# A change to a kernel

A Trainium2 kernel in Tile. Each change is traced through the code before it is run; then its result is given, and at the end why.

## The inputs

From the reference program:

~~~python
kernel_name = 'mk_conv_preact_d2_conv_nchw256_27b024'
~~~

The reference program's inputs, by name, type and shape:

~~~text
x: float32 [8, 256, 64, 64]
L0_conv_w1: float32 [32, 256]
L0_conv_b1: float32 [32]
L0_conv_w2: float32 [32, 256]
L0_conv_b2: float32 [32]
L0_conv_w3: float32 [256, 256]
L0_conv_b3: float32 [256]
L0_conv_bn1_g: float32 [320]
L0_conv_bn1_b: float32 [320]
L0_conv_bn1_m: float32 [320]
L0_conv_bn1_v: float32 [320]
L0_conv_cw1: float32 [32, 320]
L0_conv_bn2_g: float32 [32]
L0_conv_bn2_b: float32 [32]
L0_conv_bn2_m: float32 [32]
L0_conv_bn2_v: float32 [32]
L0_conv_cw2: float32 [288, 32]
L0_conv_cb2: float32 [288]
L1_conv_Wq: float32 [256, 256]
L1_conv_bq: float32 [256]
L1_conv_Wk: float32 [256, 256]
L1_conv_bk: float32 [256]
L1_conv_Wv: float32 [256, 256]
L1_conv_bv: float32 [256]
L1_conv_Wp: float32 [64, 2]
L1_conv_bp: float32 [64]
L1_conv_Wfc: float32 [2304, 256]
L1_conv_w1: float32 [256, 1, 3, 3]
L1_conv_w2: float32 [256, 1, 3, 3]
L1_conv_rate1: float32 []
L1_conv_rate2: float32 []
~~~

## The kernel

This version passes the check below.

~~~python
from contextlib import ExitStack
import numpy as np
import concourse.bass as bass
import concourse.tile as tile
from concourse import mybir
from concourse.masks import make_identity
from concourse._compat import with_exitstack
F32 = mybir.dt.float32
BF16 = mybir.dt.bfloat16
AF = mybir.ActivationFunctionType
ALU = mybir.AluOpType
AX = mybir.AxisListType
PSUM = bass.MemoryType.PSUM
DRAM = bass.MemoryType.DRAM
P = 128
C = 256
NCT = C // P
H = W = 64
HW = H * W
R = 8
BAND = R * W
NB = H // R
GN_EPS = 1e-5
BN_EPS = 1e-5
REL = 32
KK = 9
NQR = P // REL
SR = R // NQR
SHARE = C // REL
PIECE = SR * W
RUN = (SR - 1) * (W + 2) + W
TG = 3
HP = W + 2
HR = R + 2
HEADS = 4
HD = C // HEADS
KA = 7
PAD = KA // 2
WP = W + 2 * PAD
TQ = 8
NT = W // TQ
NQ = TQ * TQ
RP = R + 2 * PAD
KW = TQ + 2 * PAD
NKEY = KW * KW
CHUNK = R * KW
NPROB = 2 * CHUNK
NEG = -1.0e30
AHEAD = NB + 4
AHEAD0 = AHEAD + NB + 1
STEPS = NCT * NT // 2
TAPS_AT = (1, 3, 5), (0, 2, 4)
PRODUCTS_AT = ((1, 2, 7), (1, 2, 5), (1, 2, 7)), ((7, 14, 10), (9, 17, 13), (12, 20, 16))
CB3, CBQ, CBK, CBP, CWP0, CWP1, CW1, CW2, CBV = 0, 1, 2, 3, 4, 5, 6, 15, 24
NCHAN = 25
PG, PB, PM, PV, PB21, PG2, PB2, PM2, PV2, PCB2 = 0, 3, 6, 9, 12, 13, 14, 15, 16, 17
NPAR = 26
RLOC, RR1, RR2 = 0, WP, WP + 1
NROW = WP + 2
def taps(first, last, i, j):
    r0, r1 = max(first, 1 - i), min(last, H + 1 - i)
    return r0, r1, max(0, 1 - j), min(W, W + 1 - j)
@with_exitstack
def conv_layers_kernel(ctx: ExitStack, tc: tile.TileContext, ins: dict, out: bass.AP):
    nc = tc.nc
    x_in = ins["x"]
    B = x_in.shape[0]
    const = ctx.enter_context(tc.tile_pool(name="const", bufs=1))
    def x_tile(use, b, i):
        bufs = {"xs": 1, "xc": 2, "xr": 2}[use]
        return w0.tile([P, NCT, BAND], F32, tag=use, name=f"{use}_{b}_{i}", bufs=bufs)
    def load_x(b, i, use, t=None):
        t = x_tile(use, b, i) if t is None else t
        nc.sync.dma_start(
            out=t, in_=x_in[b].rearrange("(t p) n -> p t n", p=P)[:, :, i * BAND : (i + 1) * BAND]
        )
        return t
    late = []
    def load(name, shape, src=None, now=True):
        t = const.tile(shape, F32, name=f"c_{name}")
        late.append(lambda: nc.scalar.dma_start(out=t, in_=ins[name] if src is None else src))
        if now:
            late.pop()()
        return t
    gmat = load("gmat", [P, P])
    par = load("par", [P, NPAR])
    chan = load("chan", [P, NCT, NCHAN], ins["chan"].rearrange("(t p) n -> p t n", p=P))
    rowp = load("rowp", [P, NROW], ins["rowp"].partition_broadcast(P))
    w12 = load("w12", [P, NCT, 2 * REL], ins["w12"].rearrange("(t p) n -> p t n", p=P))
    w3 = load("w3", [P, NCT, C], ins["w3"].rearrange("(t p) n -> p t n", p=P))
    c1 = load("c1", [P, 3, REL])
    gq = load("gq", [P, P])
    gc = load("gc", [P, NCT, P])
    c2 = load("c2", [P, KK, P], now=False)
    wq = load("wq", [P, NCT, C], ins["wq"].rearrange("(t p) n -> p t n", p=P), now=False)
    wk = load("wk", [P, NCT, C], ins["wk"].rearrange("(t p) n -> p t n", p=P), now=False)
    wv = load("wv", [P, NCT, C], ins["wv"].rearrange("(t p) n -> p t n", p=P), now=False)
    wfc_in = ins["wfc"].rearrange("(t p) k n -> p t k n", p=P)
    wfc = load("wfc", [P, NCT, KK - 1, C], wfc_in[:, :, : KK - 1], now=False)
    ident = const.tile([P, P], F32, name="ident")
    make_identity(nc, ident)
    mask = load("mask", [P, NKEY], now=False)
    probs = [const.tile([P, 2, NPROB], F32, name=f"prob_{i}") for i in range(3)]
    x3n = [const.tile([P, R, HP], F32, name=f"x3n_{ct}") for ct in range(NCT)]
    h2n = [const.tile([P, SR, HP], F32, name=f"h2n_{i}") for i in range(2)]
    for t in probs + x3n + h2n:
        nc.gpsimd.memset(t, 0.0)
    def rstd_(out_, var, eps):
        nc.vector.tensor_scalar(out_, var, eps, None, ALU.add)
        nc.scalar.activation(out_, out_, AF.Sqrt)
        nc.vector.reciprocal(out_, out_)
    bn1s = const.tile([P, 3], F32, name="bn1s")
    bn1b = const.tile([P, 3], F32, name="bn1b")
    bn2s = const.tile([P, 1], F32, name="bn2s")
    bn2b = const.tile([P, 1], F32, name="bn2b")
    for s, t, g, b_, m, v, n, p in (
        (bn1s, bn1b, PG, PB, PM, PV, 3, P),
        (bn2s, bn2b, PG2, PB2, PM2, PV2, 1, P),
    ):
        rstd_(s, par[:p, v : v + n], BN_EPS)
        nc.vector.tensor_mul(s, s, par[:p, g : g + n])
        nc.vector.tensor_mul(t, s, par[:p, m : m + n])
        nc.vector.tensor_sub(t, par[:p, b_ : b_ + n], t)
    bq = const.tile([P, NCT], F32, name="bq")
    for ct in range(NCT):
        nc.vector.tensor_scalar(bq[:, ct : ct + 1], chan[:, ct, CBQ : CBQ + 1], HD**-0.5, None, ALU.mult)
    rate1, rate2 = rowp[:, RR1 : RR1 + 1], rowp[:, RR2 : RR2 + 1]
    bv = const.tile([P, NCT], F32, name="bv")
    for ct in range(NCT):
        nc.vector.tensor_mul(bv[:, ct : ct + 1], chan[:, ct, CBV : CBV + 1], rate1)
    loc = rowp[:, RLOC : RLOC + WP]
    pecol = const.tile([P, W], F32, name="pecol")
    perow = const.tile([P, WP], F32, name="perow")
    nc.vector.tensor_scalar(
        pecol, loc[:, PAD : PAD + W], chan[:, 0, CWP0 : CWP0 + 1], chan[:, 0, CBP : CBP + 1], ALU.mult, ALU.add
    )
    nc.vector.tensor_scalar(perow, loc, chan[:, 0, CWP1 : CWP1 + 1], None, ALU.mult)
    stat = ctx.enter_context(tc.tile_pool(name="stat", bufs=2))
    w0 = ctx.enter_context(tc.tile_pool(name="l0", bufs=2))
    w1 = ctx.enter_context(tc.tile_pool(name="l1", bufs=2))
    ps = ctx.enter_context(tc.tile_pool(name="ps", bufs=1, space=PSUM))
    dram = ctx.enter_context(tc.tile_pool(name="dram", bufs=3 * NB, space=DRAM))
    def layer1_loads():
        last = w1.tile([P, NCT, 1, C], F32, tag="rec", name="last", bufs=1)
        for f in late:
            f()
        nc.scalar.dma_start(out=last, in_=wfc_in[:, :, KK - 1 :])
        def first():
            nc.vector.tensor_scalar(wv, wv, rate1, None, ALU.mult)
        def difference(kt):
            nc.vector.tensor_sub(wfc[:, kt], wfc[:, kt], last[:, kt].to_broadcast([P, KK - 1, C]))
        return [first, lambda: difference(0), lambda: difference(1)]
    class Image:
        def __init__(self):
            self.x2, self.x3, self.x3q, self.xg, self.xc, self.x1 = {}, {}, {}, {}, {}, {}
            self.yp, self.vc, self.vt, self.xr, self.pe = {}, {}, {}, {}, {}
            self.qb, self.kb, self.hid, self.sums = {}, {}, {}, {}
    images = [Image() for b in range(B)]
    place, later = [0], []
    def after(n, f):
        later.append((place[0] + n, f))
    def advance():
        place[0] += 1
        ready = [f for p, f in later if p <= place[0]]
        later[:] = [d for d in later if d[0] > place[0]]
        for f in ready:
            f()
    def gn_affine(sts, means, name, done):
        n = len(sts)
        mv = stat.tile([P, n, 2], F32, name=f"mv_{name}", tag=f"mv{n}")
        for ct, st in enumerate(sts):
            nc.vector.bn_aggr(mv[:, ct, :], st)
        mean, var = mv[:, :, 0], mv[:, :, 1]
        gm, d, sc, bi = (stat.tile([P, n], F32, name=f"{v}_{name}", tag=f"{v}{n}") for v in ("gm", "d", "sc", "bi"))
        def group_means(v, k):
            pg = ps.tile([P, n], F32, name=f"pg_{name}_{k}", tag="gen", bufs=5)
            nc.tensor.matmul(pg, means, v, start=True, stop=True)
            return pg
        def a1():
            pg = group_means(mean, 0)
            after(2, lambda: a2(pg))
        def a2(pg):
            nc.vector.tensor_copy(gm, pg)
            for ct in range(n):
                c = slice(ct, ct + 1)
                nc.vector.tensor_scalar(d[:, c], pg[:, c], mean[:, c], None, ALU.subtract)
                nc.vector.tensor_scalar(d[:, c], d[:, c], d[:, c], var[:, c], ALU.mult, ALU.add)
            after(5, a3)
        def a3():
            pg = group_means(d, 1)
            after(2, lambda: a4(pg))
        def a4(pg):
            nc.vector.tensor_scalar(sc, pg, GN_EPS, None, ALU.add)
            after(2, a5)
        def a5():
            nc.scalar.activation(sc, sc, AF.Sqrt)
            after(4, a6)
        def a6():
            nc.vector.reciprocal(sc, sc)
            for ct in range(n):
                c = slice(ct, ct + 1)
                nc.vector.tensor_scalar(bi[:, c], gm[:, c], sc[:, c], -1.0, ALU.mult, ALU.mult)
            done(sc, bi)
        after(3, a1)
    def first_stats(b, i, use="xs", t=None, n=9):
        im = images[b]
        if i == 0:
            im.st0 = stat.tile([P, NCT, NB, 6], F32, tag="st", name=f"st0_{b}")
        x = load_x(b, i, use, t)
        def take():
            for ct in range(NCT):
                nc.vector.bn_stats(im.st0[:, ct, i, :], x[:, ct, :])
        after(n, take)
        return x
    def scaled_weights(b):
        im = images[b]
        def scale(sc, bi):
            im.w12s = w0.tile([P, NCT, 2 * REL], F32, tag="w12s", name=f"w12s_{b}", bufs=1)
            im.w3s = w0.tile([P, NCT, C], F32, tag="w3s", name=f"w3s_{b}", bufs=1)
            for kt in range(NCT):
                nc.vector.tensor_scalar(im.w12s[:, kt], w12[:, kt], sc[:, kt : kt + 1], None, ALU.mult)
                nc.vector.tensor_scalar(im.w3s[:, kt], w3[:, kt], sc[:, kt : kt + 1], None, ALU.mult)
            after(5, lambda: through(bi))
        def through(bi):
            pb = ps.tile([P, 1 + NCT], F32, tag="gen", name=f"pb_{b}", bufs=5)
            for m, to, w in ((0, 0, w12), (0, 64, w12), (1, 0, w3[:, :, :P]), (2, 0, w3[:, :, P:])):
                for kt in range(NCT):
                    nc.tensor.matmul(
                        pb[to : to + w.shape[2], m : m + 1], w[:, kt], bi[:, kt : kt + 1],
                        start=(kt == 0), stop=(kt == NCT - 1),
                    )
            after(2, lambda: biases(pb))
        def biases(pb):
            im.bias = w0.tile([P, 1 + NCT], F32, tag="bias", name=f"bias_{b}")
            nc.vector.tensor_add(im.bias[:, 0:1], pb[:, 0:1], par[:, PB21 : PB21 + 1])
            for ct in range(NCT):
                nc.vector.tensor_add(
                    im.bias[:, 1 + ct : 2 + ct], pb[:, 1 + ct : 2 + ct], chan[:, ct, CB3 : CB3 + 1]
                )
        gn_affine([im.st0[:, ct] for ct in range(NCT)], gmat, f"a{b}", scale)
    def small_maps(b, i):
        im = images[b]
        p12 = ps.tile([P, R // 2, W], F32, tag="gen", name=f"p12_{b}_{i}", bufs=5)
        for kt in range(NCT):
            for u in range(2):
                nc.tensor.matmul(
                    p12[64 * u : 64 * u + 64], im.w12s[:, kt, :],
                    im.xc[i][:, kt, u * BAND // 2 : (u + 1) * BAND // 2],
                    start=(kt == 0), stop=(kt == NCT - 1),
                )
        return lambda: write_maps(b, i, p12)
    def write_maps(b, i, p12):
        im = images[b]
        t = im.x2[i] = w0.tile([P, HR, W], F32, tag="x2", name=f"x2_{b}_{i}", bufs=2)
        bias = im.bias
        for u in range(2):
            r, o = u * R // 2, 64 * u
            for q, (dst, src) in enumerate(((1, 0), (0, 0), (0, 1))):
                n = W - (q != 1)
                nc.scalar.activation(
                    t[32 * q : 32 * q + 32, r + 1 : r + 1 + R // 2, dst : dst + n],
                    p12[o : o + 32, :, src : src + n], AF.Identity, bias=bias[o : o + 32, 0:1],
                )
            nc.scalar.activation(
                t[96:128, r : r + R // 2, :], p12[o + 32 : o + 64], AF.Identity, bias=bias[o + 32 : o + 64, 0:1]
            )
        nc.gpsimd.tensor_copy(t[0:32, 1 : 1 + R, 0:1], t[0:32, 1 : 1 + R, 2:3])
        nc.gpsimd.tensor_copy(t[64:96, 1 : 1 + R, W - 1 : W], t[64:96, 1 : 1 + R, W - 3 : W - 2])
        if i == 0:
            nc.gpsimd.tensor_copy(t[0:96, 0, :], t[0:96, 2, :])
        else:
            nc.gpsimd.tensor_copy(t[0:96, 0, :], im.x2[i - 1][0:96, R, :])
            nc.gpsimd.tensor_copy(im.x2[i - 1][0:96, R + 1, :], t[0:96, 1, :])
        if i == NB - 1:
            nc.gpsimd.tensor_copy(t[0:96, R + 1, :], t[0:96, R - 1, :])
    def value_maps(b, i, mt):
        im = images[b]
        if mt == 0:
            im.x3[i] = dram.tile([C, R, HP], F32, tag="x3", name=f"x3_{b}_{i}")
        p3 = ps.tile([P, BAND], F32, tag="gen", name=f"p3_{b}_{i}_{mt}", bufs=5)
        for kt in range(NCT):
            nc.tensor.matmul(
                p3, im.w3s[:, kt, mt * P : (mt + 1) * P], im.xc[i][:, kt, :],
                start=(kt == 0), stop=(kt == NCT - 1),
            )
        p3 = p3.rearrange("p (r c) -> p r c", r=R)
        nc.scalar.activation(x3n[mt][:, :, 1 : 1 + W], p3, AF.Identity, bias=im.bias[:, 1 + mt : 2 + mt])
        nc.sync.dma_start(out=im.x3[i][mt * P : (mt + 1) * P], in_=x3n[mt])
    def pieces(v, q):
        return v.rearrange("(g s) n -> g s n", s=SHARE)[:, :, q * PIECE : (q + 1) * PIECE]
    def values_by_group(b, i):
        im = images[b]
        t = im.x3q[i] = w0.tile([P, SHARE, SR + 2, HP], F32, tag="x3q", name=f"x3q_{b}_{i}", bufs=2)
        x3 = {j: im.x3[j].rearrange("(g s) r c -> g s r c", s=SHARE) for j in range(max(i - 1, 0), min(i + 2, NB))}
        for q in range(NQR):
            d = t[q * REL : (q + 1) * REL]
            lo, hi = max(q * SR - 1, 0), min(q * SR + SR + 1, R)
            nc.sync.dma_start(out=d[:, :, lo - q * SR + 1 : hi - q * SR + 1], in_=x3[i][:, :, lo:hi])
            if q == 0 and i == 0:
                nc.gpsimd.memset(d[:, :, 0], 0.0)
            elif q == 0:
                nc.sync.dma_start(out=d[:, :, 0], in_=x3[i - 1][:, :, R - 1])
            if q == NQR - 1 and i == NB - 1:
                nc.gpsimd.memset(d[:, :, SR + 1], 0.0)
            elif q == NQR - 1:
                nc.sync.dma_start(out=d[:, :, SR + 1], in_=x3[i + 1][:, :, 0])
    def x_by_group(b, i, alone):
        tag, pool = ("ex", w1) if alone else ("xg", w0)
        t = pool.tile([P, SHARE, SR, W], F32, tag=tag, name=f"xg_{b}_{i}", bufs=3 if alone else 2)
        images[b].xg[i] = t
        for q in range(NQR):
            nc.sync.dma_start(
                out=t[q * REL : (q + 1) * REL].rearrange("p s r c -> p s (r c)"), in_=pieces(x_in[b][:, i * BAND : (i + 1) * BAND], q)
            )
    def hidden_maps(b, i, at):
        im = images[b]
        hids = []
        def hidden(t):
            n = P if t == 0 else 96
            hid = w0.tile([P, R, W], F32, tag="hid", name=f"hid_{b}_{i}_{t}", bufs=2)
            nc.scalar.activation(
                hid[:n], im.x2[i][:n, t : t + R, :], AF.Relu, bias=bn1b[:n, t : t + 1], scale=bn1s[:n, t : t + 1]
            )
            hids.append(hid)
        def conv(first, last):
            if first == 0:
                im.ph = ps.tile([P, SR, W], F32, tag="gen", name=f"ph_{b}_{i}", bufs=5)
            for t in range(first, last):
                n = P if t == 0 else 96
                for q in range(NQR):
                    nc.tensor.matmul(
                        im.ph[q * REL : (q + 1) * REL], c1[:n, t], hids[t][:n, q * SR : (q + 1) * SR],
                        start=(t == 0), stop=(t == 2),
                    )
        def relu():
            nc.scalar.activation(h2n[i % 2][:, :, :W], im.ph, AF.Relu, bias=bn2b, scale=bn2s)
        hidden(0)
        for n, f in zip(at, (lambda: hidden(1), lambda: conv(0, 2), lambda: hidden(2), lambda: conv(2, 3), relu)):
            after(n, f)
    def tap_weights(b, i, u, alone, at):
        im = images[b]
        pw = ps.tile([P, TG, SR * HP], F32, tag="gen", name=f"pw_{b}_{i}_{u}", bufs=5)
        for j in range(TG):
            nc.tensor.matmul(
                pw[:, j], c2[:, TG * u + j], h2n[i % 2].rearrange("p r c -> p (r c)"), start=True, stop=True
            )
        def product(j):
            k = TG * u + j
            if alone and j == TG - 1:
                prod = w1.tile([P, NCT, RP, W], F32, tag="yp", name=f"prod_{b}_{i}_{k}", bufs=3)
                prod = prod.rearrange("p t r c -> p (t r c)")[:, : SHARE * SR * HP]
                prod = prod.rearrange("p (s n) -> p s n", s=SHARE)
            else:
                prod = w0.tile([P, SHARE, SR * HP], F32, tag="prod", name=f"prod_{b}_{i}_{k}", bufs=2)
            at = k // 3 * HP + k % 3
            nc.vector.scalar_tensor_tensor(
                prod[:, :, :RUN], pw[:, j, :RUN].unsqueeze(1).to_broadcast([P, SHARE, RUN]),
                par[:, PCB2 + k : PCB2 + k + 1],
                im.x3q[i].rearrange("p s r c -> p s (r c)")[:, :, at : at + RUN], ALU.add, ALU.mult,
            )
            if alone and j == TG - 1:
                after(9, lambda: gather(prod))
            else:
                nc.gpsimd.tensor_add(im.xg[i], im.xg[i], rows(prod))
            if k == KK - 2 + (not alone):
                if alone:
                    after(13, combine)
                after(14 if alone else 7, take)
        def rows(v):
            return v.rearrange("p s (r c) -> p s r c", c=HP)[..., :W]
        def gather(prod):
            if u == 0:
                im.part = score_tile(f"sum_{b}_{i}").rearrange("p t (s r c) -> p t s r c", r=SR, c=W)
            for t in range(2):
                nc.tensor.matmul(
                    im.part[:, t], ident, rows(prod)[:, t * SHARE // 2 : (t + 1) * SHARE // 2],
                    start=(u == 0), stop=(u == KK // TG - 1),
                )
        def combine():
            x = im.xg[i].rearrange("p s r c -> p (s r c)")
            nc.vector.tensor_add(x, im.part.rearrange("p t s r c -> p (t s r c)"), x)
        def take():
            x = im.xg[i]
            if i == 0:
                im.st1 = stat.tile([P, 2 * NB, 6], F32, tag="st1", name=f"st1_{b}")
            for t in range(2):
                v = x[:, t * SHARE // 2 : (t + 1) * SHARE // 2].rearrange("p s r c -> p (s r c)")
                nc.vector.bn_stats(im.st1[:, 2 * i + t, :], v)
            t = im.x1[i] = dram.tile([C, BAND], F32, tag="x1", name=f"x1_{b}_{i}")
            for q in range(NQR):
                v = x[q * REL : (q + 1) * REL].rearrange("p s r c -> p s (r c)")
                nc.sync.dma_start(out=pieces(t, q), in_=v)
        for j, n in enumerate(at):
            after(n, lambda j=j: product(j))
    def norm_rows(b):
        im = images[b]
        def keep(sc, bi):
            both = stat.tile([P, 2], F32, name=f"both_{b}", tag="both")
            nc.vector.tensor_copy(both[:, 0:1], sc)
            nc.vector.tensor_copy(both[:, 1:2], bi)
            after(3, lambda: by_channel(both))
        def by_channel(both):
            pg = ps.tile([P, NCT, 2], F32, tag="gen", name=f"pgc_{b}", bufs=5)
            for ct in range(NCT):
                nc.tensor.matmul(pg[:, ct], gc[:, ct], both, start=True, stop=True)
            after(2, lambda: take(pg))
        def take(pg):
            im.aff = stat.tile([P, NCT, 2], F32, name=f"aff_{b}", tag="aff")
            nc.vector.tensor_copy(im.aff, pg)
        gn_affine([im.st1], gq, f"b{b}", keep)
    def load_rows(b, i):
        im = images[b]
        yp = im.yp[i] = w1.tile([P, NCT, RP, W], F32, tag="yp", name=f"yp_{b}_{i}", bufs=3)
        x1 = {j: im.x1[j].rearrange("(t p) (r c) -> p t r c", p=P, r=R) for j in range(max(i - 1, 0), min(i + 2, NB))}
        for ct in range(NCT):
            nc.sync.dma_start(out=yp[:, ct, PAD : PAD + R], in_=x1[i][:, ct])
            if i:
                nc.sync.dma_start(out=yp[:, ct, :PAD], in_=x1[i - 1][:, ct, R - PAD :])
            if i < NB - 1:
                nc.sync.dma_start(out=yp[:, ct, PAD + R :], in_=x1[i + 1][:, ct, :PAD])
    def normalise(b, i, ct):
        im = images[b]
        v = im.yp[i][:, ct, PAD if i == 0 else 0 : PAD + R if i == NB - 1 else RP]
        nc.scalar.activation(v, v, AF.Identity, bias=im.aff[:, ct, 1:2], scale=im.aff[:, ct, 0:1])
    def strided(v, at, *dims):
        return bass.AP(v.tensor, v.offset + at, [v.ap[0], *dims])
    def values(b, j, ct):
        im = images[b]
        vc = im.vc[j, ct] = w1.tile([P, NT, CHUNK], F32, tag="vc", name=f"vc_{b}_{j}_{ct}")
        pv = ps.tile([P, R, W], F32, tag="gen", name=f"pv_{b}_{j}_{ct}", bufs=5)
        yp, first, nr = im.yp[min(j, NB - 1)], 0, R
        if j == 0:
            first, nr = PAD, R - PAD
        if j == NB:
            first, nr = R - 1, PAD + 1
        for kt in range(NCT):
            nc.tensor.matmul(
                pv[:, :nr], wv[:, kt, ct * P : (ct + 1) * P], yp[:, kt, first : first + nr],
                start=(kt == 0), stop=(kt == NCT - 1),
            )
        def windows(to, at, n):
            src, dst, a, z = (W, n), (KW, n), at * W, to * KW
            nc.scalar.copy(
                strided(vc, z + CHUNK, (CHUNK, NT - 2), dst, (1, KW)),
                strided(pv, a + TQ - PAD, (TQ, NT - 2), src, (1, KW)),
            )
            far, m = (NT - 1) * CHUNK, KW - PAD
            nc.scalar.copy(
                strided(vc, z + PAD, (far - PAD, 2), dst, (1, m)), strided(pv, a, (W - m, 2), src, (1, m))
            )
            for d in range(1, PAD + 1):
                nc.scalar.copy(
                    strided(vc, z + PAD - d, (far + m - 1 - PAD + 2 * d, 2), dst),
                    strided(pv, a + d, (W - 1 - 2 * d, 2), src),
                )
        def reflect(to, at):
            nc.scalar.copy(vc[:, :, to * KW : (to + 1) * KW], vc[:, :, at * KW : (at + 1) * KW])
        if j == NB:
            windows(0, 1, PAD)
            windows(2 * PAD - 1, 0, 1)
            for d in range(1, PAD):
                reflect(PAD - 1 + d, PAD - 1 - d)
        elif j:
            windows(0, 0, R)
        else:
            windows(PAD, 0, R - PAD)
            for d in range(1, PAD + 1):
                reflect(PAD - d, PAD + d)
    def value_tile(b, j, u):
        im = images[b]
        n = min(R, WP - j * R) * KW
        pvt = ps.tile([CHUNK, 2, C], F32, tag="gen", name=f"pvt_{b}_{j}_{u}", bufs=5)
        for g in range(2):
            for ct in range(NCT):
                nc.tensor.transpose(pvt[:n, g, ct * P : (ct + 1) * P], im.vc[j, ct][:, 2 * u + g, :n], ident)
        vt = im.vt[j, u] = w1.tile([CHUNK, 2, C], F32, tag="vt", name=f"vt_{b}_{j}_{u}", bufs=9)
        nc.scalar.copy(vt[:n], pvt[:n])
    def new_keys(i):
        return 2 * PAD if i else PAD, PAD + R if i == NB - 1 else KW
    def position(b, i):
        first, last = new_keys(i)
        n, a = last - first, i * R + first
        pe = images[b].pe[i] = w1.tile([P, KW - PAD, W], F32, tag="pe", name=f"pe_{b}_{i}", bufs=1)
        nc.gpsimd.tensor_add(
            pe[:, :n],
            pecol.unsqueeze(1).to_broadcast([P, n, W]),
            perow[:, a : a + n].unsqueeze(2).to_broadcast([P, n, W]),
        )
    def queries(b, i, ct):
        im = images[b]
        nm = f"{b}_{i}_{ct}"
        kb = im.kb[i, ct] = w1.tile([P, KW, WP], F32, tag="kb", name=f"kb_{nm}", bufs=3)
        if i:
            nc.gpsimd.tensor_copy(kb[:, : 2 * PAD], im.kb[i - 1, ct][:, R:])
        qb = im.qb[i, ct] = w1.tile([P, NT, TQ, TQ], F32, tag="qb", name=f"qb_{nm}")
        pq = ps.tile([P, R, W], F32, tag="gen", name=f"pq_{nm}", bufs=5)
        for kt in range(NCT):
            nc.tensor.matmul(
                pq, wq[:, kt, ct * P : (ct + 1) * P], im.yp[i][:, kt, PAD : PAD + R],
                start=(kt == 0), stop=(kt == NCT - 1),
            )
        nc.scalar.activation(
            qb.rearrange("p t r c -> p r t c"), pq.rearrange("p r (t c) -> p r t c", c=TQ),
            AF.Identity, bias=bq[:, ct : ct + 1], scale=HD**-0.5,
        )
    def keys(b, i, ct):
        im = images[b]
        first, last = new_keys(i)
        kb, pe = im.kb[i, ct], im.pe[i]
        bk = chan[:, ct, CBK : CBK + 1]
        pieces = []
        for a in range(first, last, R):
            n = min(R, last - a)
            pk = ps.tile([P, R, W], F32, tag="gen", name=f"pk_{b}_{i}_{ct}_{a}", bufs=5)
            for kt in range(NCT):
                nc.tensor.matmul(
                    pk[:, :n], wk[:, kt, ct * P : (ct + 1) * P], im.yp[i][:, kt, a : a + n],
                    start=(kt == 0), stop=(kt == NCT - 1),
                )
            pieces.append((a, n, pk))
        def finish():
            for a, n, pk in pieces:
                nc.vector.scalar_tensor_tensor(
                    kb[:, a : a + n, PAD : PAD + W], pk[:, :n], bk, pe[:, a - first : a - first + n],
                    ALU.add, ALU.add,
                )
                for d in range(1, PAD + 1):
                    src = (W, n), (W - 1 - 2 * d, 2)
                    nc.vector.scalar_tensor_tensor(
                        strided(kb, a * WP + PAD - d, (WP, n), (W - 1 + 2 * d, 2)), strided(pk, d, *src), bk,
                        strided(pe, (a - first) * W + d, *src), ALU.add, ALU.add,
                    )
            if i in (0, NB - 1):
                after(2, reflect)
        def reflect():
            for d in range(1, PAD + 1):
                to, at = (PAD - d, PAD + d) if i == 0 else (last - 1 + d, last - 1 - d)
                nc.scalar.copy(kb[:, to], kb[:, at])
        return finish
    half = [slice(0, HD), slice(HD, P)]
    turn = [0]
    def score_tile(nm):
        return ps.tile([P, 2, 512], F32, tag="sco", name=f"sco_{nm}")
    def scores(b, i, ct, m, sco):
        im = images[b]
        qb, kb = im.qb[i, ct], im.kb[i, ct]
        nm = f"{b}_{i}_{ct}_{m}"
        for t in range(2):
            for h in range(2):
                c0 = (2 * m + t) * TQ
                nc.tensor.matmul(
                    sco[half[t], h, :NKEY], qb[half[h], 2 * m + t].rearrange("p r c -> p (r c)"),
                    kb[half[h], :, c0 : c0 + KW], start=True, stop=True,
                )
        prob = probs[turn[0] % len(probs)]
        turn[0] += 1
        nmax = w1.tile([P, 2], F32, tag="nmax", name=f"nmax_{nm}", bufs=4)
        for h in range(2):
            nc.vector.tensor_tensor_reduce(
                prob[:, h, :NKEY], sco[:, h, :NKEY], mask, -1.0, 3.0e38, ALU.add, ALU.min, nmax[:, h : h + 1]
            )
        return prob, nmax
    def exponentials(nm, prob, nmax):
        tot = w1.tile([P, 2], F32, tag="tot", name=f"tot_{nm}", bufs=4)
        for h in range(2):
            nc.scalar.activation(
                prob[:, h, :NKEY], prob[:, h, :NKEY], AF.Exp, bias=nmax[:, h : h + 1], scale=-1.0,
                accum_out=tot[:, h : h + 1],
            )
        return tot
    def probabilities(prob, tot):
        nc.vector.reciprocal(tot, tot)
        for h in range(2):
            nc.scalar.activation(prob[:, h, :NKEY], prob[:, h, :NKEY], AF.Copy, scale=tot[:, h : h + 1])
    def transposed(nm, prob):
        ptp = ps.tile([CHUNK, 2, 2, P], F32, tag="gen", name=f"ptp_{nm}", bufs=5)
        for h in range(2):
            for ch in range(2):
                nc.tensor.transpose(ptp[:, h, ch], prob[:, h, ch * CHUNK : (ch + 1) * CHUNK], ident)
        pt = w1.tile([CHUNK, 2, 2, P], F32, tag="pt", name=f"pt_{nm}")
        nc.scalar.copy(pt, ptp)
        return pt
    def weighted_values(b, i, ct, m, pt, sco):
        im = images[b]
        po = sco[:, 0, 256 : 256 + 2 * NQ].rearrange("p (r c) -> p r c", r=R)
        for t in range(2):
            for ch in range(2):
                n = min(R, WP - (i + ch) * R) * KW
                for h in range(2):
                    nc.tensor.matmul(
                        po[half[h], :, t * TQ : (t + 1) * TQ],
                        im.vt[i + ch, m][:n, t, (2 * ct + h) * HD : (2 * ct + h + 1) * HD],
                        pt[:n, h, ch, t * NQ : (t + 1) * NQ],
                        start=(ch == 0), stop=(ch == 1),
                    )
        return po
    def add_values(b, i, ct, m, po):
        x = images[b].xr[i][:, ct].rearrange("p (r c) -> p r c", r=R)[:, :, 2 * m * TQ : 2 * (m + 1) * TQ]
        nc.vector.scalar_tensor_tensor(x, po, bv[:, ct : ct + 1], x, ALU.add, ALU.add)
    def depthwise_begin(b, i, ct):
        im = images[b]
        r0 = i * R
        nm = f"{b}_{i}_{ct}"
        yp = im.yp[i]
        lo, hi = (r0 + 1 if i else 0), min(r0 + R + 1, H)
        hid = im.hid[i, ct] = w1.tile([P, R + 2, W], F32, tag="hid1", name=f"hid1_{nm}", bufs=3)
        if i:
            nc.scalar.copy(hid[:, 0:2], im.hid[i - 1, ct][:, R : R + 2])
        for ra0, rb0 in ((lo, lo + 1), (lo + 1, hi)) if i == 0 else ((lo, hi),):
            acc = ps.tile([P, R, W], F32, tag="acc", name=f"acc1_{nm}_{ra0}")
            nc.scalar.activation(
                acc[:, : rb0 - ra0], yp[:, ct, PAD + ra0 - r0 : PAD + rb0 - r0], AF.Copy,
                scale=chan[:, ct, CW1 + 4 : CW1 + 5],
            )
            def tap(k, acc=acc, ra0=ra0, rb0=rb0):
                ra, rb, ca, cb = taps(ra0, rb0, k // 3, k % 3)
                o = acc[:, ra - ra0 : rb - ra0, ca:cb]
                dr, dc = k // 3 - 1 + PAD - r0, k % 3 - 1
                nc.vector.scalar_tensor_tensor(
                    o, yp[:, ct, ra + dr : rb + dr, ca + dc : cb + dc],
                    chan[:, ct, CW1 + k : CW1 + k + 1], o, ALU.mult, ALU.add,
                )
            def relu(acc=acc, ra0=ra0, rb0=rb0):
                nc.scalar.activation(hid[:, ra0 - r0 + 1 : rb0 - r0 + 1, :], acc[:, : rb0 - ra0], AF.Relu)
            ks = [k for k in range(KK) if k != 4 and taps(ra0, rb0, k // 3, k % 3)[0] < taps(ra0, rb0, k // 3, k % 3)[1]]
            if rb0 < hi:
                for k in ks:
                    tap(k)
                relu()
        return [lambda k=k: tap(k) for k in ks], relu
    def depthwise_middle(b, i, ct):
        r0 = i * R
        hid = images[b].hid[i, ct]
        acc = ps.tile([P, R, W], F32, tag="acc", name=f"acc2_{b}_{i}_{ct}")
        nc.scalar.activation(acc, hid[:, 1 : R + 1, :], AF.Copy, scale=chan[:, ct, CW2 + 4 : CW2 + 5])
        def tap(k):
            ra, rb, ca, cb = taps(r0, r0 + R, k // 3, k % 3)
            o = acc[:, ra - r0 : rb - r0, ca:cb]
            dr, dc = k // 3 - r0, k % 3 - 1
            nc.vector.scalar_tensor_tensor(
                o, hid[:, ra + dr : rb + dr, ca + dc : cb + dc],
                chan[:, ct, CW2 + k : CW2 + k + 1], o, ALU.mult, ALU.add,
            )
        return [lambda k=k: tap(k) for k in range(KK) if k != 4], acc
    def depthwise_end(b, i, ct, acc):
        oc = w1.tile([P, BAND], F32, tag="oc", name=f"oc_{b}_{i}_{ct}")
        nc.scalar.activation(oc, acc.rearrange("p r c -> p (r c)"), AF.Copy, scale=rate2)
        return oc
    def branch_weights(b, i, ct, m, j, ex):
        pf = ps.tile([P, R, W], F32, tag="gen", name=f"pf_{b}_{i}_{ct}_{m}_{j}", bufs=5)
        for kt in range(NCT):
            nc.tensor.matmul(
                pf, wfc[:, kt, 2 * m + j, ct * P : (ct + 1) * P],
                images[b].yp[i][:, kt, PAD : PAD + R],
                start=(kt == 0), stop=(kt == NCT - 1),
            )
        nc.scalar.activation(ex[:, j].rearrange("p (r c) -> p r c", r=R), pf, AF.Exp)
    def dynamic_sum(b, i, ct, ex, oc):
        tot = ex[:, 1]
        xr = images[b].xr[i]
        engine = nc.vector if (b, i, ct) == (B - 1, NB - 1, NCT - 1) else nc.gpsimd
        engine.tensor_add(tot, tot, ex[:, 0])
        rec = w1.tile([P, BAND], F32, tag="rec", name=f"rec_{b}_{i}_{ct}", bufs=1)
        n = BAND // 2
        def quotient():
            nc.vector.tensor_scalar(tot, tot, 1.0, 1.0e37, ALU.add, ALU.min)
            nc.vector.reciprocal(rec[:, :n], tot[:, :n])
            after(3, second)
        def second():
            nc.vector.reciprocal(rec[:, n:], tot[:, n:])
            after(2, weigh)
        def weigh():
            engine.tensor_mul(tot, tot, rec)
            engine.tensor_mul(oc, oc, tot)
            engine.tensor_add(xr[:, ct], xr[:, ct], oc)
            if ct == NCT - 1:
                after(6, store)
        def store():
            nc.sync.dma_start(
                out=out[b].rearrange("(t p) n -> p t n", p=P)[:, :, i * BAND : (i + 1) * BAND], in_=xr
            )
        after(5, quotient)
    def beside(g, s):
        b, i = divmod(g, NB)
        bn, inx = divmod(g + 1, NB)
        mid, end = [], []
        early = i in (0, NB - 1)
        if g >= 0:
            if s == 2 - early:
                mid.append(lambda: queries(b, i, 1))
            if s == 3 - early:
                mid.append(lambda: keys(b, i, 1))
        early = inx in (0, NB - 1)
        if 0 <= g + 1 < B * NB:
            if s == 5 - early:
                mid.append(lambda: position(bn, inx))
            if s == 6 - early:
                mid.append(lambda: queries(bn, inx, 0))
            if s == 7 - early:
                mid.append(lambda: keys(bn, inx, 0))
        if g >= 0 and i < NB - 1:
            if s in (4, 5):
                mid.append(lambda: values(b, i + 2, s - 4))
            if s in (6, 7):
                end.append(lambda: value_tile(b, i + 2, s - 6))
        if g > 0 and i and s in (0, 1):
            mid.append(lambda: value_tile(b, i + 1, s + 2))
        if i == NB - 1 and 0 <= b + 1 < B:
            if s in (4, 5):
                mid.append(lambda: values(b + 1, 0, s - 4))
            if s in (6, 7):
                end.append(lambda: value_tile(b + 1, 0, 2 * s - 12))
                end.append(lambda: value_tile(b + 1, 0, 2 * s - 11))
        if g >= 0 and i == 0:
            if s == 0:
                mid += [lambda: values(b, 1, 0), lambda: values(b, 1, 1)]
                end.append(lambda: value_tile(b, 1, 0))
            if s in (1, 2):
                mid.append(lambda: value_tile(b, 1, 2 * s - 1))
            if s == 1:
                end.append(lambda: value_tile(b, 1, 2))
        nxt = [(b, i + 2, 0)] if g >= 0 and i + 2 < NB else []
        if i == NB - 1 and 0 <= b + 1 < B:
            nxt = [(b + 1, 0, 0), (b + 1, 1, 1)]
        for bb, ii, d in nxt:
            if s == d:
                end.append(lambda bb=bb, ii=ii: load_rows(bb, ii))
            if s in (d + 1, d + 2):
                end.append(lambda bb=bb, ii=ii, d=d: normalise(bb, ii, s - d - 1))
        alone = g < 0
        if 0 <= g + AHEAD < B * NB:
            bq_, iq = divmod(g + AHEAD, NB)
            if alone and s == 0:
                mid.append(lambda: small_maps(bq_, iq)())
            if s == (2 if alone else 0):
                (mid if alone else end).append(lambda: value_maps(bq_, iq, 0))
            if s == (3 if alone else 1):
                mid.append(lambda: value_maps(bq_, iq, 1))
        if 0 <= g + AHEAD - 1 < B * NB and s == (2 if alone else 1):
            at = (3, 7, 8, 12, 16) if alone else (5, 13, 14, 19, 21)
            end.append(lambda: hidden_maps(*divmod(g + AHEAD - 1, NB), at))
        if 0 <= g + AHEAD - 2 < B * NB and s in TAPS_AT[alone]:
            u = TAPS_AT[alone].index(s)
            end.append(
                lambda: tap_weights(*divmod(g + AHEAD - 2, NB), u, g < -1, PRODUCTS_AT[g < -1][u])
            )
        return mid, end
    def steer(g, s):
        b, i = divmod(g, NB)
        if s == (2 if g >= 0 else 3) and i == NB - 2 and 0 <= b + 1 < B:
            norm_rows(b + 1)
        n = g + AHEAD + 1
        if s == 2 and n % NB == 0 and 0 < n < B * NB:
            scaled_weights(n // NB)
        if s == (3 if g < -1 else 7) and g + AHEAD0 < B * NB:
            first_stats(*divmod(g + AHEAD0, NB), n=40 if g < -1 else 9)
        if s == 5 and 0 <= g + 1 < B * NB:
            bn, inx = divmod(g + 1, NB)
            xr = images[bn].xr[inx] = x_tile("xr", bn, inx)
            nc.sync.dma_start(out=xr, in_=images[bn].x1[inx].rearrange("(t p) n -> p t n", p=P))
        if s == (0 if g < 0 else 4) and 0 <= g + 1 + AHEAD < B * NB:
            bn, inx = divmod(g + 1 + AHEAD, NB)
            if inx not in images[bn].xc:
                images[bn].xc[inx] = load_x(bn, inx, "xc")
        if s == 5 and 0 <= g - 1 + AHEAD < B * NB:
            values_by_group(*divmod(g - 1 + AHEAD, NB))
        if s == 4 and 0 <= g - 1 + AHEAD < B * NB:
            x_by_group(*divmod(g - 1 + AHEAD, NB), g < -2)
    with tc.manual_schedule():
        for i, use in enumerate(("xc", "xc", "xr", "xr", "xs", None, None, None)):
            t = None
            if use is None:
                t = w1.tile([P, NCT, RP, W], F32, tag="yp", name=f"x_{i}", bufs=3)
                t = t.rearrange("p t r c -> p t (r c)")[:, :, :BAND]
            x = first_stats(0, i, use, t)
            if use == "xc":
                images[0].xc[i] = x
            advance()
        for r in range(NB, AHEAD0 - AHEAD):
            first_stats(*divmod(r, NB))
        for _ in range(10):
            advance()
        scaled_weights(0)
        for _ in range(32):
            advance()
        for n, f in enumerate(layer1_loads()):
            after(4 * STEPS * (3 + n), f)
        pending, before, conv = [], None, None
        for g in range(-AHEAD, B * NB):
            b, i = divmod(g, NB)
            for s in range(STEPS):
                ct, m = divmod(s, NT // 2)
                mid, end = beside(g, s)
                steer(g, s)
                if g >= 0:
                    if s == 0 and g + AHEAD < B * NB:
                        mid.append(small_maps(*divmod(g + AHEAD, NB)))
                    nm = f"{b}_{i}_{ct}_{m}"
                    sco = score_tile(nm)
                    weighted = [(a, weighted_values(*a, pt, sco)) for a, pt in pending]
                    prob, nmax = scores(b, i, ct, m, sco)
                    for a, po in weighted:
                        add_values(*a, po)
                    pending = [] if before is None else [(before[:-1], transposed(nm, before[-1]))]
                    tot = exponentials(nm, prob, nmax)
                advance()
                if g >= 0:
                    ex, exb = w1.tile([P, 2, BAND], F32, tag="ex", name=f"ex_{nm}", bufs=3), ex if m else None
                    branch_weights(b, i, ct, m, 0, ex)
                    if m in (0, 2):
                        todo = list(conv[0])
                    for _ in range(2):
                        todo.pop(0)()
                advance()
                if g >= 0:
                    probabilities(prob, tot)
                rest = [f() for f in mid]
                advance()
                for f in rest:
                    if f:
                        f()
                if g >= 0:
                    for _ in range(2 if m % 2 == 0 else len(todo)):
                        todo.pop(0)()
                    before = (b, i, ct, m, prob)
                advance()
                if g >= 0:
                    branch_weights(b, i, ct, m, 1, ex)
                    if exb is not None:
                        after(4, lambda ex=ex, exb=exb: nc.gpsimd.tensor_add(ex, ex, exb))
                    if m == 1:
                        conv[1]()
                        conv = depthwise_middle(b, i, ct)
                    if m == NT // 2 - 1:
                        oc = depthwise_end(b, i, ct, conv[1])
                        after(4, lambda a=(b, i, ct, ex, oc): dynamic_sum(*a))
                if s % 4 == 3 and 0 <= (g * NCT + ct + 1) < B * NB * NCT:
                    gn, cn = divmod(g * NCT + ct + 1, NCT)
                    conv = depthwise_begin(*divmod(gn, NB), cn)
                advance()
                for f in end:
                    f()
                advance()
        for last in (before, None):
            sco = score_tile(f"end{last is None}")
            weighted = [(a, weighted_values(*a, pt, sco)) for a, pt in pending]
            for a, po in weighted:
                add_values(*a, po)
            pending = [] if last is None else [(last[:-1], transposed("end", last[-1]))]
        for _ in range(40):
            advance()
def _layout(inputs):
    a = {k.replace("L0_conv_", "a_").replace("L1_conv_", "b_"): np.asarray(v) for k, v in inputs.items()}
    f = np.float32
    arr = {"x": a["x"].reshape(a["x"].shape[0], C, HW)}
    arr["w12"] = np.concatenate([a["a_w2"].T, a["a_w1"].T], axis=1)
    arr["w3"] = a["a_w3"].T
    def branch(v):
        o = np.zeros((P, 3) + v.shape[1:], f)
        u = v[REL:].reshape((REL, 3, 3) + v.shape[1:])
        o[:96] = np.moveaxis(u, 2, 0).reshape((96, 3) + v.shape[1:])
        o[96:, 0] = v[:REL]
        return o
    arr["c1"] = branch(a["a_cw1"].T)
    quarter = np.tile(np.eye(REL, dtype=f) / NQR, (NQR, 1))
    arr["gq"] = np.tile(quarter, (1, NQR))
    arr["gc"] = np.repeat(quarter, SHARE, axis=1).reshape(P, NCT, P)
    par = np.zeros((P, NPAR), f)
    for at, n in ((PG, "g"), (PB, "b"), (PM, "m"), (PV, "v")):
        par[:, at : at + 3] = branch(a[f"a_bn1_{n}"])
    par[:, PB21] = np.concatenate([a["a_b2"], a["a_b1"]] * 2)
    for at, n in ((PG2, "g"), (PB2, "b"), (PM2, "m"), (PV2, "v")):
        par[:, at] = np.tile(a[f"a_bn2_{n}"], NQR)
    par[:, PCB2 : PCB2 + KK] = np.tile(a["a_cb2"].reshape(REL, KK), (NQR, 1))
    arr["par"] = par
    c2 = a["a_cw2"].reshape(REL, KK, REL).transpose(2, 1, 0)
    arr["c2"] = np.zeros((P, KK, P), f)
    for q in range(NQR):
        arr["c2"][q * REL : (q + 1) * REL, :, q * REL : (q + 1) * REL] = c2
    chan = np.zeros((C, NCHAN), f)
    chan[:, CB3] = a["a_b3"]
    chan[:, CBQ] = a["b_bq"]
    chan[:, CBK] = a["b_bk"]
    chan[:, CBV] = a["b_bv"]
    chan[:, CBP] = np.tile(a["b_bp"], HEADS)
    chan[:, CWP0 : CWP0 + 2] = np.tile(a["b_Wp"], (HEADS, 1))
    chan[:, CW1 : CW1 + KK] = a["b_w1"].reshape(C, KK)
    chan[:, CW2 : CW2 + KK] = a["b_w2"].reshape(C, KK)
    arr["chan"] = chan
    arr["wq"], arr["wk"], arr["wv"] = a["b_Wq"].T, a["b_Wk"].T, a["b_Wv"].T
    arr["wfc"] = a["b_Wfc"].reshape(C, KK, C)[:, [0, 1, 2, 3, 5, 6, 7, 8, 4]].transpose(2, 1, 0)
    loc = np.pad(np.linspace(-1.0, 1.0, W, dtype=f), PAD, mode="reflect")
    arr["rowp"] = np.concatenate(
        [loc, a["b_rate1"].reshape(1), a["b_rate2"].reshape(1)]
    )
    arr["gmat"] = np.kron(np.eye(P // 8, dtype=f), np.full((8, 8), 0.125, f))
    q, k = np.arange(NQ), np.arange(NKEY)
    dr = k[None] // KW - q[:, None] // TQ
    dc = k[None] % KW - q[:, None] % TQ
    inside = (dr >= 0) & (dr < KA) & (dc >= 0) & (dc < KA)
    arr["mask"] = np.tile(np.where(inside, 0.0, NEG).astype(f), (2, 1))
    return {n: np.ascontiguousarray(v) for n, v in arr.items()}
def kernel(**inputs):
    import concourse.bacc as bacc
    from concourse.bass_utils import run_bass_kernel_spmd
    arrays = _layout(inputs)
    nc = bacc.Bacc("TRN2", target_bir_lowering=False, num_devices=1)
    aps = {
        n: nc.dram_tensor(f"in_{n}", a.shape, mybir.dt.from_np(a.dtype), kind="ExternalInput").ap()
        for n, a in arrays.items()
    }
    shape = arrays["x"].shape
    out = nc.dram_tensor("out_x", shape, F32, kind="ExternalOutput").ap()
    with tile.TileContext(nc) as tc:
        conv_layers_kernel(tc, aps, out)
    r = run_bass_kernel_spmd(nc, [{f"in_{n}": a for n, a in arrays.items()}], core_ids=[0])
    return r.results[0]["out_x"].reshape(shape[0], C, H, W)
~~~

## The check

Each version is built for the chip and then run in the instruction-level simulator with its race detector on. The run must end, and the outputs must be finite and agree with the reference within bounds. A version can fail by a data race, a semaphore race, a deadlock, NaN or inf, wrong values, a read of memory that it has not written, or a refusal by the build. The simulator fills memory that was never written with NaN and refuses most reads of bytes that still belong to an earlier tile. Tile gives a tile its slot at its first write; tiles of one tag take their slots in the order in which the code first writes them, while other ready work may be reordered; a deadlock over slots is found when the kernel is built.

## Change 1, to the kernel above

~~~diff
--- before.py
+++ after.py
@@ -690,9 +690,9 @@
                 mid.append(lambda: queries(b, i, 1))
             if s == 3 - early:
                 mid.append(lambda: keys(b, i, 1))
-        early = inx in (0, NB - 1)
+        early = 4 if g == -1 else inx in (0, NB - 1)
         if 0 <= g + 1 < B * NB:
-            if s == 5 - early:
+            if s == 5 - early and g >= 0:
                 mid.append(lambda: position(bn, inx))
             if s == 6 - early:
                 mid.append(lambda: queries(bn, inx, 0))
@@ -706,11 +706,12 @@
         if g > 0 and i and s in (0, 1):
             mid.append(lambda: value_tile(b, i + 1, s + 2))
         if i == NB - 1 and 0 <= b + 1 < B:
-            if s in (4, 5):
-                mid.append(lambda: values(b + 1, 0, s - 4))
-            if s in (6, 7):
-                end.append(lambda: value_tile(b + 1, 0, 2 * s - 12))
-                end.append(lambda: value_tile(b + 1, 0, 2 * s - 11))
+            lead = 1 if g < 0 else 0
+            if s in (4 - lead, 5 - lead):
+                mid.append(lambda: values(b + 1, 0, s + lead - 4))
+            if s in (6 - lead, 7 - lead):
+                end.append(lambda: value_tile(b + 1, 0, 2 * (s + lead) - 12))
+                end.append(lambda: value_tile(b + 1, 0, 2 * (s + lead) - 11))
         if g >= 0 and i == 0:
             if s == 0:
                 mid += [lambda: values(b, 1, 0), lambda: values(b, 1, 1)]
@@ -722,10 +723,12 @@
         nxt = [(b, i + 2, 0)] if g >= 0 and i + 2 < NB else []
         if i == NB - 1 and 0 <= b + 1 < B:
             nxt = [(b + 1, 0, 0), (b + 1, 1, 1)]
+        if g == -2 and s in (5, 7):
+            end.append(lambda: load_rows(0, (s - 5) // 2))
         for bb, ii, d in nxt:
-            if s == d:
+            if s == d and g >= 0:
                 end.append(lambda bb=bb, ii=ii: load_rows(bb, ii))
-            if s in (d + 1, d + 2):
+            if s in (d + 1, d + 2) and (bb, ii) != (0, 0):
                 end.append(lambda bb=bb, ii=ii, d=d: normalise(bb, ii, s - d - 1))
         alone = g < 0
         if 0 <= g + AHEAD < B * NB:
@@ -739,16 +742,21 @@
         if 0 <= g + AHEAD - 1 < B * NB and s == (2 if alone else 1):
             at = (3, 7, 8, 12, 16) if alone else (5, 13, 14, 19, 21)
             end.append(lambda: hidden_maps(*divmod(g + AHEAD - 1, NB), at))
-        if 0 <= g + AHEAD - 2 < B * NB and s in TAPS_AT[alone]:
-            u = TAPS_AT[alone].index(s)
-            end.append(
-                lambda: tap_weights(*divmod(g + AHEAD - 2, NB), u, g < -1, PRODUCTS_AT[g < -1][u])
-            )
+        for gg in (g - 1, g):
+            own = s + STEPS * (g - gg) - {-1: 4, 0: 2}.get(gg, 0)
+            if 0 <= gg + AHEAD - 2 < B * NB and own in TAPS_AT[gg < -1]:
+                u = TAPS_AT[gg < -1].index(own)
+                end.append(
+                    lambda gg=gg, u=u: tap_weights(*divmod(gg + AHEAD - 2, NB), u, gg < -1, PRODUCTS_AT[gg < -1][u])
+                )
         return mid, end
     def steer(g, s):
         b, i = divmod(g, NB)
         if s == (2 if g >= 0 else 3) and i == NB - 2 and 0 <= b + 1 < B:
             norm_rows(b + 1)
+        if (g, s) == (-1, 0):
+            for ct in range(NCT):
+                normalise(0, 0, ct)
         n = g + AHEAD + 1
         if s == 2 and n % NB == 0 and 0 < n < B * NB:
             scaled_weights(n // NB)
@@ -785,6 +793,7 @@
             advance()
         for n, f in enumerate(layer1_loads()):
             after(4 * STEPS * (3 + n), f)
+        position(0, 0)
         pending, before, conv = [], None, None
         for g in range(-AHEAD, B * NB):
             b, i = divmod(g, NB)
~~~

### Trace

**1. Hunks, in order.**
- `beside`, first hunk: at g = -1 `early` is 4, so `queries(0,0,0)` goes to s = 2 and `keys(0,0,0)` to s = 3. `position` needs g >= 0. Tags kb, qb, gen, pe.
- Second hunk: `lead` moves `values(0,0,·)` and its `value_tile` calls one step earlier at g = -1. Tags vc, vt, gen.
- Third hunk: `load_rows(0,0)` and `load_rows(0,1)` move to g = -2, s = 5 and 7. The in-loop `normalise(0,0,·)` is dropped. Tag yp.
- Fourth hunk: `tap_weights` of gg = -1 is delayed 4 steps and that of gg = 0 by 2. Touches gen, prod, h2n, x3q, xg, x1.
- `steer`: `normalise(0,0,ct)` at (-1, 0).
- Main: `position(0, 0)` before the loop, tag pe with one buffer.

**2. The clock.** STEPS = 2*8//2 = 8 and AHEAD = 8+4 = 12. One step of the main loop calls `advance()` six times: after the exponentials, after `branch_weights`, after `mid`, after `rest`, after the depthwise part and after `end`. Write s.k for the k-th. `steer` runs before s.1; `end` runs between s.5 and s.6. `range(NB, AHEAD0 - AHEAD)` is range(8, 9), and `first_stats(*divmod(8, 8))` indexes `images[1]`, so B is at least 2 and bands 8 to 15 exist.

**3. pe and the first queries.** Is pe written before it is read? `position(0, 0)` uses `pecol` and `perow`, both written in the preamble; n = 14-3 = 11 fits `KW - PAD` = 11. `keys(0,0,0)` at g = -1, s = 3 and `keys(0,0,1)` at g = 0, s = 3-1 = 2 read it. The next pe is `position(0,1)` at g = 0, s = 5, after both. Closed by those step numbers.

**4. x1 and aff before yp.** Band 7's taps are at gg = -3, undelayed (`get(gg, 0)`). Its u = 2 is in `end` of s = 4; product 7 runs 17 advances later, at s = 7.4, and take 14 after that, at g = -2, s = 1.6. `norm_rows(0)` follows at g = -2, s = 3 and takes 3+2+5+2+2+4+3+2 = 23 advances, ending at s = 6.5. `normalise(0,0,·)` at g = -1, s = 0 is later, and `load_rows(0,0)` at g = -2, s = 5 has all x1 written. `normalise(0,1,·)` stays at g = -1, s = 2 and 3. No missing writer here.

**5. yp, three slots.** The `alone` products with j = 2 also use this tag. Band 8: u = 0 is written at g = -2, s = 2.3 and gathered at 3.6; u = 1 is written at 4.6 and gathered at 6.3; u = 2 is written at g = -1, s = 0.1 and gathered at 1.4. The yp tiles of bands 0 and 1 arrive at g = -2, s = 5 and 7. At most three are live; `load_rows(0,2)` comes at g = 0, s = 0, after the gather at 1.4. The tag fits.

**6. Values earlier.** At g = -1, `s + lead - 4` gives 0 and 1 at s = 3 and 4; value tiles 0, 1 fall at s = 5 and 2, 3 at s = 6. Each reads both vc tiles, written before. `values(0,1,·)` waits for g = 0. Sound.

**7. Which trips reach the delayed taps?** For gg = -1 (band 9, image 1 band 1): in g = -1, own = s-4 gives s = 5 and 7 for u = 0 and 1. In g = 0, gg = g-1, own = s+8-4 = 5 gives s = 1 for u = 2. For gg = 0 (band 10): own = s-2 gives s = 3, 5, 7. For later gg, own = s+8 from the previous trip is never in (1, 3, 5). Each u occurs once, and gg and u are bound as defaults.

**8. h2n under the delay.** Band 9 reads h2n[1] last in `end` of g = 0, s = 1. Band 11 rewrites it through `hidden_maps` of g = 0, s = 1, whose relu comes 21 advances later. Band 10 reads h2n[0] until g = 0, s = 7; band 12's relu is in g = 1. Contents agree.

**9. x3q, two slots.** Band 11's `values_by_group` is at g = 0, s = 5 and needs band 9's slot. It is enough that band 9's last product is written into the program earlier. With `at` = (1, 2, 7) and the call between s = 1.5 and 1.6, counts 1 to 7 are s = 1.6 and 2.1 to 2.6. Product 8 runs at s = 2.6, before s = 5. Closed, with a couple of steps to spare.

**10. xg, two slots.** `x_by_group` is called by `if s == 4 and 0 <= g - 1 + AHEAD < B * NB`, with `alone` being g < -2. Band 8 (g = -3) therefore takes tag "ex". Band 9 (g = -2), band 10 (g = -1) and band 11 (g = 0) take tag "xg", `bufs=3 if alone else 2`, so two. Band 11 needs a slot from band 9 or 10.

When is band 9's xg last read? At product 8, `k == KK - 2 + (not alone)` is 8 == 8, then `after(14 if alone else 7, take)`. Product 8 ran at g = 0, s = 2.6; seven advances on are s = 3.1 to 3.6 and then s = 4.1. `take` is written out at s = 4.1. It reads xg with `bn_stats` and with four `nc.sync.dma_start(out=pieces(t, q), in_=v)`.

`steer(0, 4)` runs before 4.1. So the four loads of band 11's xg, also `nc.sync.dma_start`, precede those stores. Band 10 offers no slot either: its taps only begin at g = 0, s = 3 and its take is in g = 1.

**11. What follows?** Band 11's first write waits for the release of band 9's tile, which depends on the stores of `take`. Those stores sit behind the waiting load on the same SP queue, inside `with tc.manual_schedule()`, where the written order is the schedule. The load waits for the store and the store is behind the load. Without the delay, `take` of band 9 would fall at g = 0, s = 0.1, well ahead of s = 4; the four-step shift lands it exactly one advance late. Could reordering rescue it? Only if the scheduler moved the stores past the load; the inside of `manual_schedule` is not printed, but its name and the hand-placed `after` delays point against that.

**12. Other trips.** For gg = 0, take falls at g = 1, s = 2.1, ahead of band 12's `x_by_group` at g = 1, s = 4. From gg = 1 on the timing is undelayed. Band 11 is the only trip affected. The operands of the moved calls are those of the same engines as before, so no new legality question arises.

**13. Weighing.** Steps 3 to 9 show no wrong data. Step 10 is a cycle over the two xg slots, met while the schedule is formed, before any value is computed. The forecast is a deadlock reported by the build, with a remaining chance that the scheduler hoists the stores.

Verdict before the run: it deadlocks (chance of passing: 8 in 100).

### Result

The version deadlocked.

~~~text
DeadlockException: Deadlock detected!
Tile xg_1_3_1967 (needed by I-1968, InstDMACopy from kernel.py::312) is waiting for a slot of tag 'xg' of pool 'l0' (bufs=2); all of that tag's slots are held by xg_1_1_1395, xg_1_2_1558.
Tile pw_1_3_0_2419 (needed by I-2420, InstMatmult from kernel.py::344) is waiting for a slot of tag 'gen' of pool 'ps' (bufs=5); all of that tag's slots are held by p3_1_5_1_2401, pf_0_1_0_1_0_2385, pf_0_1_0_1_1_2409, pvt_0_2_3_2394, pw_1_2_2_2256.
If the tiles on a line above must be live at the same time, raise bufs= for their tag or give some of them another tag.
  line 923, in kernel: with tile.TileContext(nc) as tc:
~~~

## Trying a fix

Steps 10 and 11 found it: xg_1_3_1967, needed by I-1968, is band 11, and xg_1_1_1395 and xg_1_2_1558 are bands 9 and 10. The pw_1_3_0_2419 line is likely its consequence. Band 11's load must follow band 9's `take`; moving that load keeps the delayed taps.

~~~diff
--- before.py
+++ after.py
@@ -773,5 +773,5 @@
         if s == 5 and 0 <= g - 1 + AHEAD < B * NB:
             values_by_group(*divmod(g - 1 + AHEAD, NB))
-        if s == 4 and 0 <= g - 1 + AHEAD < B * NB:
+        if s == (5 if g == 0 else 4) and 0 <= g - 1 + AHEAD < B * NB:
             x_by_group(*divmod(g - 1 + AHEAD, NB), g < -2)
     with tc.manual_schedule():
~~~

Band 9's `take` is written at g = 0, s = 4.1, so its stores now precede band 11's loads at s = 5 and free the slot. Band 11's first product comes only after the taps of g = 1, s = 1. Band 10's `take` at g = 1, s = 2.1 still precedes band 12's loads at s = 4. No buffer is added. The gen line may hide a separate PSUM shortage, but its slots fit a stall behind the blocked SP queue. Chance of passing: 86 in 100.

The patched version passed the check.

The pass confirms that writing band 11's loads after `take` opens the cycle, and that the `gen` wait hid no shortage; it does not prove each hunk alone, and the patched version was not run on a chip. The patch cures the fault for the check with both `xg` slots as they were. It keeps every delay of the change and gives up one step of lead for that load; the other printed trips need no mending.

## Why change 1 failed

The rule comes from the message and the code: a tile's first write waits until a slot of its tag is released, so the accesses that end the older tile's life must not stand behind that write on its own queue, nor depend on work that does. Here the stores of `take` and the loads of band 11 are both issued by `nc.sync`, and the loads were written first. The message names instructions far beyond I-1968, which fits queues that advance separately; that each keeps its written order inside `manual_schedule` is inferred. Before the change, band 9's undelayed `take` fell in the first advance of s = 7 of g = -1, well before `steer(0, 4)` wrote band 11's loads.

On a chip. The build stops while the instructions are being ordered, so no program exists and nothing reaches a chip.

The trace in hindsight. Step 10 decided it, and its count of s = 4.1 holds.

Step 4 is false: "product 7 runs 17 advances later, at s = 7.4". It is j = 1 of u = 2, count 20, so g = -2, s = 0.1, and `take` is at s = 2.3, not 1.6. That still precedes `norm_rows` at s = 3.

Step 5 is false: "u = 2 is written at g = -1, s = 0.1 and gathered at 1.4". Count 16 gives g = -2, s = 7.3, gathered at g = -1, s = 0.6. Three live yp tiles remain the maximum.

Step 1 is false where it says that `tap_weights` of gg = -1 "is delayed 4 steps". It misses that the change also replaces `TAPS_AT[alone]`, which is (0, 2, 4) at g = -1, by `TAPS_AT[gg < -1]`, which is (1, 3, 5) there. For u = 2, and so for `take`, the delay against the kernel above is five steps, from g = -1, s = 7.1. The count in step 11, g = 0, s = 0.1, is that of the changed code with only the 4 taken out, not that of the kernel above.

Step 11 also rested on the unprinted inside of `manual_schedule`; the failing run shows that no reordering rescued this order. The pass of the patched version shows that moving one load call by one step is enough.

To carry over. When work that ends a tile's life is delayed in a hand-ordered kernel, count the advances to its last deferred read and check that this read does not now stand behind the load that needs the slot, on the same queue or through a dependency.
